# QKV projection, paged attention and low-rank adapter layers over 64 sequences

A Trainium2 kernel in raw Bass, and a series of changes to it. Each change is traced through the code, then its result is given.

`build` runs `project`, `attend` and `finish` in turn over one eight-bank PSUM tensor `ps`, and hands data between them through the DRAM tensors in `scratch`. In `attend`, SP loads keys, queries and new V rows into two-parity buffers, Act and DVE split the operands and form the softmax, and PE runs `score`, `turn_probs` and `weigh` for 64 sequences of eight key heads. For each sequence Pool's `gather` fills `v` in two halves: four copies put the new rows from `v_new` into the diagonal blocks of the fifth key tile, which DVE zeroed once, and four indirect DMAs fetch the cached rows. Explicit semaphores order all of this: `weigh` waits on `v_loaded[half]` and `v_new_placed[half]`, and its `group_done` lets `gather` refill that half.

## The inputs

The reference program's inputs, by name, type and shape:

~~~text
x: float32 [64, 32, 512]
itok_Bx16_0_63: int32 [64, 16]
itok_B_207_1644: int32 [64]
itok_B_6_15: int32 [64]
itok_B_3_7: int32 [64]
itok_B_0_23: int32 [64]
L0_cond_Wq: float32 [4096, 512]
L0_cond_Wk: float32 [1024, 512]
L0_cond_Wv: float32 [1024, 512]
L0_cond_Wo: float32 [512, 4096]
L0_cond_q_norm_w: float32 [128]
L0_cond_k_norm_w: float32 [128]
L0_cond_k_cache: float32 [64, 32, 8, 128]
L0_cond_v_cache: float32 [64, 32, 8, 128]
L1_cond_base_weight: float32 [512, 512]
L1_cond_base_bias: float32 [512]
L1_cond_lora_A_w: float32 [32, 16, 512]
L1_cond_lora_B_w: float32 [32, 512, 16]
L2_cond_A: float32 [8, 512, 16]
L2_cond_B: float32 [8, 16, 512]
L3_cond_W: float32 [512, 512]
L3_cond_b: float32 [512]
L3_cond_lora_As: float32 [32, 512, 16]
L3_cond_lora_Bs: float32 [32, 16, 512]
~~~

## The kernel

This version passes the check below. Parts that the changes do not touch are left out, as marked.

~~~python
from contextlib import ExitStack
import numpy as np
import concourse.bass as bass
from concourse import mybir
F32 = mybir.dt.float32
F32R = mybir.dt.float32r
I32 = mybir.dt.int32
ALU = mybir.AluOpType
ACT = mybir.ActivationFunctionType
P = 128
BATCH, SEQ, HID = 64, 32, 512
D, HQ, HK = 128, 32, 8
REP = HQ // HK
PAGES, PSIZE, NPP = 64, 32, 16
CACHED = NPP * PSIZE
KEYS = CACHED + SEQ
TOKENS = BATCH * SEQ
TILES = TOKENS // P
BPT = P // SEQ
KT = HID // P
CH = 512
HPC = CH // D
V_CHUNKS = HK * D // CH
K_CHUNKS = HK * D // CH
Q_CHUNKS = HQ * D // CH
THETA, EPS = 10000.0, 1e-6
SCALE = 1.0 / float(np.sqrt(D))
MASKED = 1e30
RANK = 16
LORA_SCALE = 2.0
PI_BELOW = float(np.nextafter(np.float32(np.pi), np.float32(0)))
# ... lines 32 to 34 left out
ANGLE_STEPS = 9
TABLE_STEPS = 20
def wait(eng, sem, count):
    if isinstance(count, int) and count <= 0:
        return
    eng.wait_ge(sem, count)
def wait_all(eng, passed, *waits):
    for sem, count in waits:
        wait(eng, sem, count)
    eng.sem_inc(passed, 1)
def build_identity(eng, ident, ready):
    eng.memset(ident[:, :], 0.0).then_inc(ready, 1)
    eng.wait_ge(ready, 1)
    eng.affine_select(out=ident[:, :], in_=ident[:, :], compare_op=ALU.not_equal, fill=1.0,
                      base=0, pattern=[[-1, P]], channel_multiplier=1).then_inc(ready, 1)
def project(nc, ps, a, scratch):
    with ExitStack() as ctx:
        def sb(name, shape, dt=F32):
            return ctx.enter_context(nc.sbuf_tensor("p_" + name, shape, dt))
        def sem(name):
            return ctx.enter_context(nc.semaphore("p_" + name))
# ... lines 56 to 83 left out
        vout = sb("vout", [P, 2, CH])
        kout = sb("kout", [P, 2, BPT, HPC, SEQ])
        qout_h = sb("qout_h", [P, 2, BPT, HPC, SEQ], F32R)
        qout_l = sb("qout_l", [P, 2, BPT, HPC, SEQ], F32R)
        consts_loaded = sem("consts_loaded")
        x_loaded = sem("x_loaded")
# ... lines 90 to 114 left out
        PAIR = 2 * TILES
        V_UNITS = V_CHUNKS * TILES
        K_UNITS = K_CHUNKS * TILES
        PAIRS = (V_CHUNKS + K_CHUNKS + Q_CHUNKS) // 2
        N_ROT = (PAIRS - 1) * PAIR
        LAG = 2
        block = ctx.enter_context(nc.Block())
        def over_pairs(eng, body):
            for pair in range(3):
                body(pair, pair)
            with eng.Fori(3, PAIRS) as pair:
                body(pair, 3)
        def rot_kind(pair_kind, n):
            kind = pair_kind + (n // PAIR)
            return None if kind < 1 else "k" if kind == 1 else "q"
        @block.sync
        def _(sp):
            def load_w(chunk, par):
                wait(sp, w_lo_ready, KT * (chunk - 1))
                sp.dma_start(wraw[:, par, :, :], a["w_all"][chunk] if isinstance(chunk, int)
                             else a["w_all"][bass.ds(chunk, 1), :, :, :].rearrange("a p k n -> p (a k) n"))\
                  .then_inc(w_loaded[par], 16)
            load_w(0, 0)
            for quarter in range(4):
                wait(sp, x_lo_ready, quarter)
                sp.dma_start(xstage[:, :, :], a["xT"][:, quarter, :, :]).then_inc(x_loaded, 16)
                if quarter == 0:
                    load_w(1, 1)
            def store(pair, n, kind):
                r = PAIR * (pair - 1) + n
                par, t, c = n % 2, n % TILES, (n % PAIR) // TILES
                seqs = slice(BPT * t, BPT * t + BPT)
                if kind == "k":
                    wait(sp, k_copied, r + 1)
                    dst = scratch["k"][seqs, :, HPC * c:HPC * c + HPC, :]
                    sp.dma_start(dst.rearrange("b d h s -> d b (h s)"),
                                 kout[:, par, :, :, :].rearrange("d b h s -> d b (h s)")).then_inc(stored[par], 16)
                    return
                head = (2 * (pair - 2) + n // TILES) * HPC
                if not isinstance(head, int):
                    head = sp.snap(head)
                for name, src, done in (("qh", qout_h, q_hi_copied), ("ql", qout_l, q_lo_copied)):
                    wait(sp, done, r - K_UNITS + 1)
                    dst = scratch[name][seqs, :, bass.ds(head, HPC), :]
                    sp.dma_start(dst.rearrange("b d h s -> d b (h s)"),
                                 src[:, par, :, :, :].bitcast(F32).rearrange("d b h s -> d b (h s)"))\
                      .then_inc(stored[par], 16)
            def body(pair, kind):
                for n in range(PAIR):
                    t, c = n % TILES, n // TILES
                    if t == 0 and kind * 2 + c >= 1:
                        chunk = 2 * pair + c + 1
                        if not isinstance(pair, int):
                            chunk = sp.snap(chunk)
                        load_w(chunk, (c + 1) % 2)
                    if kind == 0:
                        wait(sp, v_copied, n + 1)
                        sp.dma_start(scratch["v"][P * t:P * t + P, CH * c:CH * c + CH], vout[:, n % 2, :])\
                          .then_inc(v_stored[n % 2], 16)
                    m = n - LAG
                    if rot_kind(kind, m):
                        store(pair, m, rot_kind(kind, m))
            over_pairs(sp, body)
            for m in range(-LAG, 0):
                store(PAIRS, m, "q")
            for par in range(2):
                sp.wait_ge(v_stored[par], 16 * V_UNITS // 2)
                sp.wait_ge(stored[par], 16 * K_UNITS // 2 + 32 * (N_ROT - K_UNITS) // 2)
            sp.wait_ge(w_loaded[0], 16 * (PAIRS + 1))
        @block.gpsimd
        def _(pool):
            pool.dma_start(pos_i[:, :], a["seqlen_by_tile"]).then_inc(consts_loaded, 16)
            pool.dma_start(row_in_seq[:, :], a["row_in_seq"]).then_inc(consts_loaded, 16)
            pool.dma_start(inv_freq[:, :], a["inv_freq"]).then_inc(consts_loaded, 16)
            pool.dma_start(norm_w[:, 0, :], a["k_norm"]).then_inc(consts_loaded, 16)
            pool.dma_start(norm_w[:, 1, :], a["q_norm"]).then_inc(consts_loaded, 16)
            build_identity(pool, ident, ident_ready)
            pool.memset(minus_half[:, :], -0.5).then_inc(pool_step, 1)
            def body(pair, kind):
                if kind == 0:
                    return
                side = 0 if kind == 1 else 1
                for n in range(PAIR):
                    r, par, t = PAIR * (pair - 1) + n, n % 2, n % TILES
                    wait(pool, proj_ready, r + 1)
                    wait(pool, rotated_ready, r - 1)
                    if kind == 1 and n == 0:
                        pool.wait_ge(table_step, TABLE_STEPS)
                    swapped = proj[:, par, :, :].rearrange("p h (a c) -> p h a c", a=2)[:, :, ::-1, :]
                    pool.tensor_tensor(by_sin[:, par, :, :].rearrange("p h (a c) -> p h a c", a=2), swapped,
                                       sin_w[:, side, t:t + 1, :].rearrange("p o (a c) -> p o a c", a=2)
                                       .to_broadcast([P, HPC, 2, D // 2]), ALU.mult).then_inc(by_sin_ready, 1)
                    pool.wait_ge(table_step, TABLE_STEPS)
                    pool.wait_ge(ss_ready, r + 1)
                    pool.tensor_scalar(mean_sq[:, par, :], ss[:, par, :], 1.0 / D, EPS, ALU.mult, ALU.add)\
                        .then_inc(pool_step, 1)
                    pool.wait_ge(pool_step, r + 2)
                    wait(pool, normed_ready, r - 1)
                    pool.tensor_tensor(rinv[:, par, :], mean_sq[:, par, :], minus_half[:, :], ALU.pow)\
                        .then_inc(rinv_ready, 1)
            over_pairs(pool, body)
        @block.scalar
        def _(act):
            def split_next(pair, n):
                t, c = n % TILES, n // TILES
                if t % 3 == 0 and 3 <= t <= 12:
                    kt, par = t // 3 - 1, (c + 1) % 2
                    act.wait_ge(w_loaded[par], 16 * (pair + 1 + c))
                    wait(act, mm_done, PAIR * pair + TILES * c)
                    act.copy(wh[:, par, kt, :], wraw[:, par, kt, :]).then_inc(w_hi_ready, 1)
# ... lines 225 to 230 left out
            def sines():
                act.wait_ge(table_step, ANGLE_STEPS)
                act.activation(sine[:, :, :], angle[:, :, :], ACT.Sin).then_inc(sines_ready, 1)
                act.activation(cosine, angle[:, :, :], ACT.Sin, scale=0.5).then_inc(sines_ready, 1)
            def turned_out(pair, n, kind):
                r, par = PAIR * (pair - 1) + n, n % 2
                src = ps[:, 4 + par, :].rearrange("d (h b s) -> d b h s", h=HPC, b=BPT)
                act.wait_ge(turned, r + 1)
                if kind == "k":
                    wait(act, stored[par], 16 * ((r // 2)))
                    act.copy(kout[:, par, :, :, :], src).then_inc(k_copied, 1)
                else:
                    before = 16 * (K_UNITS // 2) + 32 * (PAIR // 2) * (pair - 2) + 32 * (n // 2)
                    wait(act, stored[par], before)
                    act.copy(qout_h[:, par, :, :, :], src).then_inc(q_hi_copied, 1)
            def body(pair, kind):
                for n in range(PAIR):
# ... lines 248 to 274 left out
        def _(dve):
# ... lines 276 to 291 left out
            def step(instruction):
                nonlocal done
                instruction.then_inc(table_step, 1)
                done += 1
                dve.wait_ge(table_step, done)
# ... lines 297 to 328 left out
            def lo_out(pair, n, kind):
                if kind == "k":
                    return
                r, par = PAIR * (pair - 1) + n, n % 2
                src = ps[:, 4 + par, :].rearrange("d (h b s) -> d b h s", h=HPC, b=BPT)
                wait(dve, q_hi_copied, r - K_UNITS + 1)
                dve.tensor_tensor(qout_l[:, par, :, :, :], src, qout_h[:, par, :, :, :].bitcast(F32), ALU.subtract)\
                   .then_inc(q_lo_copied, 1)
            def body(pair, kind):
# ... lines 338 to 363 left out
        def _(pe):
            pe.wait_ge(ident_ready, 2)
            def turn(pair, n, kind):
                r, par = PAIR * (pair - 1) + n, n % 2
                pe.wait_ge(normed_ready, r + 1)
                if isinstance(r, int) and r < K_UNITS + 2:
                    wait(pe, k_copied, r - 1)
                else:
                    wait(pe, q_lo_copied, r - K_UNITS - 1)
                for h in range(HPC):
                    last = pe.transpose(ps[:, 4 + par, P * h:P * h + P], normed[:, par, h, :], ident[:, :])
                last.then_inc(turned, 1)
            def body(pair, kind):
                for n in range(PAIR):
                    g, t, c = PAIR * pair + n, n % TILES, n // TILES
                    if t == 0:
                        pe.wait_ge(w_lo_ready, KT * (2 * pair + c + 1))
                    if kind == 0 and c == 0 and t % 4 == 0:
                        pe.wait_ge(x_lo_ready, t // 4 + 1)
                    if kind == 0 or (kind == 1 and n < 4):
                        wait(pe, v_copied, g - 3)
                    else:
                        wait(pe, ss_ready, g - V_UNITS - 3)
                    cols = slice(P * (t % 4), P * (t % 4) + P)
                    for kt in range(KT):
                        for x_part, w_part in ((xh, wh), (xl, wh), (xh, wl)):
                            last = pe.matmul(ps[:, n % 4, :], x_part[:, t // 4, kt, cols], w_part[:, c, kt, :],
                                             start=(kt == 0 and x_part is xh and w_part is wh),
                                             stop=(kt == KT - 1 and w_part is wl))
                    last.then_inc(mm_done, 1)
                    m = n - LAG
                    if rot_kind(kind, m):
                        turn(pair, m, rot_kind(kind, m))
            over_pairs(pe, body)
            for m in range(-LAG, 0):
                turn(PAIRS, m, "q")
def attend(nc, ps, a, scratch):
    with ExitStack() as ctx:
        def sb(name, shape, dt=F32):
            return ctx.enter_context(nc.sbuf_tensor("a_" + name, shape, dt))
        def sem(name):
            return ctx.enter_context(nc.semaphore("a_" + name))
        RING = 4
        KEY_TILES = CACHED // P + 1
        HALF_HEADS = HK // 2
        HALF = HALF_HEADS * D
        GATHERS = KEY_TILES - 1
        HALVES = HK // HALF_HEADS
        SLOTS = 4
        HALF_KEYS = KEYS // 2
        SETUP_STEPS = 3
        OUT_BANK = 6
        def turn_bank(n, new=False):
            return 4 + (n + n // HALF_HEADS + new) % 2
        CACHE_PARTS = 4
        kcache = sb("kcache", [P, PAGES, HK, PSIZE])
        kraw = sb("kraw", [P, 2, NPP + 1, HK, PSIZE])
        khi = sb("khi", [P, RING, KEYS], F32R)
        klo = sb("klo", [P, RING, KEYS], F32R)
        qhi = sb("qhi", [P, 2, HQ * SEQ], F32R)
        qlo = sb("qlo", [P, 2, HQ * SEQ], F32R)
        v = sb("v", [P, 2, KEY_TILES, HALF])
        v_new = sb("v_new", [P, 2, HALVES, D])
        key_pos = sb("key_pos", [P, KEYS])
        mask = sb("mask", [P, 2, KEYS])
        seqlen_i = sb("seqlen_i", [P, BATCH], I32)
        seqlen = sb("seqlen", [P, BATCH])
        page_of_row = sb("page_of_row", [P, BATCH * GATHERS], I32)
        half_row = sb("half_row", [P, 2])
        vrow = sb("vrow", [P, 2, BATCH * GATHERS], I32)
        vrow_now = sb("vrow_now", [P, 2, 2, GATHERS], I32)
        scores = sb("scores", [P, 2, KEYS])
        nmax = sb("nmax", [P, 2])
        probs = sb("probs", [P, SLOTS, KEYS])
        probs_new = sb("probs_new", [P, 2, HALF_HEADS, SEQ])
        sums = sb("sums", [P, 4])
        rsum = sb("rsum", [P, 4])
        probsT = sb("probsT", [P, 2, GATHERS, P])
        probsT_new = sb("probsT_new", [P, 2, P])
        oT = sb("oT", [P, 2, HK, REP * SEQ])
        ident = sb("ident", [P, P])
        consts_loaded = sem("consts_loaded")
        kcache_loaded = sem("kcache_loaded")
        kraw_loaded = [sem("kraw_loaded0"), sem("kraw_loaded1")]
        q_loaded = [sem("q_loaded0"), sem("q_loaded1")]
        v_loaded = [sem("v_loaded0"), sem("v_loaded1")]
        v_new_loaded = [sem("v_new_loaded0"), sem("v_new_loaded1")]
        v_new_placed = [sem("v_new_placed0"), sem("v_new_placed1")]
        o_stored = [sem("o_stored0"), sem("o_stored1")]
        pool_passed = sem("pool_passed")
        dve_passed = sem("dve_passed")
        ident_ready = sem("ident_ready")
        key_pos_ready = sem("key_pos_ready")
        zeroed = sem("zeroed")
        setup_done = sem("setup_done")
        vrow_now_ready = sem("vrow_now_ready")
        mask_ready = sem("mask_ready")
        k_hi_ready = sem("k_hi_ready")
        k_lo_ready = sem("k_lo_ready")
        qk_done = sem("qk_done")
        scores_masked = sem("scores_masked")
        probs_ready = sem("probs_ready")
        probs_turned = sem("probs_turned")
        probsT_ready = sem("probsT_ready")
        new_turned = sem("new_turned")
        probsT_new_ready = sem("probsT_new_ready")
# ... lines 470 to 475 left out
        PAIR = 2 * HK
        UNITS = BATCH * HK
# ... lines 478 to 486 left out
        def there(i, n, total=UNITS):
            return not isinstance(i, int) or 0 <= PAIR * i + n < total
        @block.sync
        def _(sp):
            page = [sp.alloc_register(f"page{j}") for j in range(NPP)]
            def load_keys(b, par, source):
                sp.load(page, a["block_table"][bass.ds(b, 1), :])
                wait(sp, k_lo_ready, HK * (b - 1))
                for j in range(NPP):
                    at = sp.snap(page[j], min_val=0, max_val=PAGES - 1)
                    sp.dma_start(kraw[:, par, j, :, :], source[:, bass.ds(at, 1), :, :])\
                      .then_inc(kraw_loaded[par], 16)
                sp.dma_start(kraw[:, par, NPP, :, :], scratch["k"][bass.ds(b, 1), :, :, :]
                             .rearrange("o d h s -> d (o h) s")).then_inc(kraw_loaded[par], 16)
            def load_q(b, par):
                wait(sp, qk_done, HK * (b - 1))
                for dst, name in ((qhi, "qh"), (qlo, "ql")):
                    sp.dma_start(dst[:, par, :].bitcast(F32), scratch[name][bass.ds(b, 1), :, :, :]
                                 .rearrange("o d h s -> d (o h s)")).then_inc(q_loaded[par], 16)
            def load_new_v(b, par):
                for half in range(HALVES):
                    wait(sp, v_new_placed[half], HALF_HEADS * (b - 1))
                for half in range(HALVES):
                    src = scratch["v"][bass.ds(SEQ * b, SEQ), HALF * half:HALF * half + HALF]
                    sp.dma_start(v_new[:, par, half, :], src.rearrange("s (h d) -> h s d", h=HALF_HEADS))\
                      .then_inc(v_new_loaded[par], 16)
            def store(b, par):
                sp.wait_ge(oT_ready, 2 * (b + 1))
                sp.dma_start(scratch["o"][bass.ds(b, 1), :, :, :].rearrange("o d h s -> d (o h s)"),
                             oT[:, par, :, :].rearrange("d h q -> d (h q)")).then_inc(o_stored[par], 16)
            def sequence(b, par):
                if not (isinstance(b, int) and b in (0, BATCH - 1)):
                    load_keys(b + 1, 1 - par, kcache)
                    load_q(b + 1, 1 - par)
                    load_new_v(b + 1, 1 - par)
                if not (isinstance(b, int) and b == 0):
                    store(b - 1, 1 - par)
            for b in range(2):
                load_keys(b, b, a["k_cacheT"])
                load_q(b, b)
                load_new_v(b, b)
            for part in range(CACHE_PARTS):
                pages = slice(PAGES // CACHE_PARTS * part, PAGES // CACHE_PARTS * (part + 1))
                sp.dma_start(kcache[:, pages, :, :], a["k_cacheT"][:, pages, :, :]).then_inc(kcache_loaded, 16)
            sp.wait_ge(kcache_loaded, 16 * CACHE_PARTS)
            sequence(0, 0)
            sequence(1, 1)
            with sp.Fori(1, BATCH // 2 - 1) as i:
                for par in range(2):
                    sequence(sp.snap(2 * i + par), par)
            sequence(BATCH - 2, 0)
            sequence(BATCH - 1, 1)
            store(BATCH - 1, 1)
            for par in range(2):
                sp.wait_ge(o_stored[par], 16 * BATCH // 2)
        @block.gpsimd
        def _(pool):
            pool.dma_start(seqlen_i[:, :], a["seqlen_all"]).then_inc(consts_loaded, 16)
            pool.dma_start(page_of_row[:, :], a["page_of_row"]).then_inc(consts_loaded, 16)
            pool.dma_start(half_row[:, :], a["half_row"]).then_inc(consts_loaded, 16)
            build_identity(pool, ident, ident_ready)
            pool.iota(key_pos[:, 0:CACHED], pattern=[[1, CACHED]], base=0, channel_multiplier=0,
                      allow_small_or_imprecise_dtypes=True).then_inc(key_pos_ready, 1)
            pool.memset(key_pos[:, CACHED:KEYS], -1.0).then_inc(key_pos_ready, 1)
            pool.wait_ge(setup_done, SETUP_STEPS)
            def gather(i, par):
                b = 2 * i + par
                if not isinstance(b, int):
                    b = pool.snap(b)
                for half in range(2):
                    wait(pool, v_loaded[half], 16 * GATHERS * (b - 1))
                pool.tensor_copy(vrow_now[:, par, :, :], vrow[:, :, bass.ds(GATHERS * b, GATHERS)])\
                    .then_inc(vrow_now_ready, 1)
                wait_all(pool, pool_passed, (vrow_now_ready, b + 1))
                for half in range(2):
                    wait_all(pool, pool_passed, (group_done, 2 * (b - 1) + half + 1))
                    wait_all(pool, pool_passed, (v_new_loaded[par], 16 * HALVES * (i + 1)),
                             (v_loaded[1 - half], 16 * GATHERS * (b + half)))
                    for h in range(HALF_HEADS):
                        rows, cols = slice(SEQ * h, SEQ * h + SEQ), slice(D * h, D * h + D)
                        pool.tensor_copy(v[rows, half, GATHERS, cols], v_new[rows, par, half, :])\
                            .then_inc(v_new_placed[half], 1)
                    wait_all(pool, pool_passed, (v_new_placed[half], HALF_HEADS * (b + 1)))
                    for j in range(GATHERS):
                        pool.indirect_dma_start(
                            v[:, half, j, :], None, a["v_rows"],
                            bass.IndirectOffsetOnAxis(ap=vrow_now[:, par, half, j:j + 1], axis=0))\
                            .then_inc(v_loaded[half], 16)
            pool.wait_ge(zeroed, 1)
            gather(0, 0)
            gather(0, 1)
            with pool.Fori(1, BATCH // 2) as i:
                for par in range(2):
                    gather(i, par)
        @block.scalar
        def _(act):
            def split_high(i, n):
                u, par = PAIR * i + n, n // HK
                if n % HK == 0:
                    act.wait_ge(kraw_loaded[par], 16 * (NPP + 1) * (i + 1))
                wait(act, qk_done, u - RING + 1)
                act.copy(khi[:, n % RING, :].rearrange("d (j s) -> d j s", s=PSIZE), kraw[:, par, :, n % HK, :])\
                   .then_inc(k_hi_ready, 1)
            def exponentials(i, n):
                u, par = PAIR * i + n, n % 2
                act.wait_ge(scores_masked, u + 1)
                wait(act, probs_turned, u - SLOTS + 1)
                wait(act, new_scaled, u - SLOTS + 1)
                wait(act, rsum_ready, u - 3)
                act.activation(probs[:, n % SLOTS, :], scores[:, par, :], ACT.Exp, bias=nmax[:, par:par + 1],
                               scale=-1.0, accum_out=sums[:, n % 4:n % 4 + 1]).then_inc(probs_ready, 1)
            def turned_out(i, n):
                u, par = PAIR * i + n, n % 2
                act.wait_ge(probs_turned, u + 1)
                wait(act, pv_done, u - 1)
                act.copy(probsT[:, par, :, :].rearrange("k j q -> k (j q)"), ps[:, turn_bank(n), :])\
                   .then_inc(probsT_ready, 1)
                if n % HALF_HEADS == HALF_HEADS - 1:
                    group, g_par = (PAIR // HALF_HEADS) * i + n // HALF_HEADS, (n // HALF_HEADS) % 2
                    act.wait_ge(new_turned, group + 1)
                    wait(act, group_done, group - 1)
                    act.copy(probsT_new[:, g_par, :], ps[:, turn_bank(n, True), 0:P]).then_inc(probsT_new_ready, 1)
            def step(i, n):
                if there(i, n - 5):
                    turned_out(i, n - 5)
                if there(i, n - 3):
                    exponentials(i, n - 3)
                if there(i, n):
                    split_high(i, n)
            over_units(act, step, 5)
        @block.vector
        def _(dve):
            dve.memset(v[:, :, GATHERS, :], 0.0).then_inc(zeroed, 1)
            dve.wait_ge(consts_loaded, 48)
            dve.tensor_copy(seqlen[:, :], seqlen_i[:, :]).then_inc(setup_done, 1)
# ... lines 622 to 626 left out
            def make_mask(i, n):
                b, par = 2 * i + n // HK, n // HK
                dve.tensor_scalar(mask[:, par, :], key_pos[:, :], seqlen[:, bass.ds(b, 1)], MASKED,
                                  ALU.is_ge, ALU.mult).then_inc(mask_ready, 1)
            def split_low(i, n):
# ... lines 632 to 646 left out
            def invert_sum(i, n):
                u = PAIR * i + n
                dve.wait_ge(probs_ready, u + 1)
                dve.reciprocal(rsum[:, n % 4:n % 4 + 1], sums[:, n % 4:n % 4 + 1]).then_inc(rsum_ready, 1)
            def scale(i, n):
                u = PAIR * i + n
                dve.wait_ge(rsum_ready, u + 1)
                dve.tensor_scalar(probs[:, n % SLOTS, 0:CACHED], probs[:, n % SLOTS, 0:CACHED],
                                  rsum[:, n % 4:n % 4 + 1], None, ALU.mult).then_inc(probs_scaled, 1)
                group, place = (PAIR // HALF_HEADS) * i + n // HALF_HEADS, n % HALF_HEADS
                if place == 0:
                    wait(dve, new_turned, group - 1)
                dve.tensor_scalar(probs_new[:, (n // HALF_HEADS) % 2, place, :], probs[:, n % SLOTS, CACHED:KEYS],
                                  rsum[:, n % 4:n % 4 + 1], None, ALU.mult).then_inc(new_scaled, 1)
            def group_out(i, n):
                group, b_par = (PAIR // HALF_HEADS) * i + n // HALF_HEADS, (n // HK) % 2
                half = (n % HK) // HALF_HEADS
                if half == 0:
                    wait(dve, o_stored[b_par], 16 * (i + n // PAIR))
                dve.wait_ge(group_done, group + 1)
                dve.tensor_copy(oT[:, b_par, HALF_HEADS * half:HALF_HEADS * (half + 1), :].rearrange("d h q -> d (h q)"),
                                ps[:, OUT_BANK + half, :]).then_inc(oT_ready, 1)
            def step(i, n):
# ... lines 670 to 677 left out
                if there(i, n - 1):
                    split_low(i, n - 1)
                if there(i, n - 6) and (n - 6) % HALF_HEADS == HALF_HEADS - 1:
                    group_out(i, n - 6)
            over_units(dve, step, 6)
        @block.tensor
        def _(pe):
            pe.wait_ge(ident_ready, 2)
            def score(i, n):
# ... lines 687 to 690 left out
                wait(pe, scores_masked, u - 1)
                q_cols = slice(P * h, P * h + P)
                for part in range(2):
                    keys = slice(HALF_KEYS * part, HALF_KEYS * part + HALF_KEYS)
                    out = ps[:, 2 * par + part, 0:HALF_KEYS]
                    pe.matmul(out, qhi[:, b_par, q_cols], khi[:, n % RING, keys], start=True, stop=False)
# ... lines 697 to 699 left out
            def turn_probs(i, n):
                u, par = PAIR * i + n, n % 2
                pe.wait_ge(probs_scaled, u + 1)
                group, place = (PAIR // HALF_HEADS) * i + n // HALF_HEADS, n % HALF_HEADS
                if place == 1:
                    wait(pe, probsT_new_ready, group)
                else:
                    wait(pe, probsT_ready, u if place == 0 else u - 1)
                for j in range(GATHERS):
                    last = pe.transpose(ps[:, turn_bank(n), P * j:P * j + P], probs[:, n % SLOTS, P * j:P * j + P],
                                        ident[:, :])
                last.then_inc(probs_turned, 1)
                if place == HALF_HEADS - 1:
                    pe.wait_ge(new_scaled, u + 1)
                    wait(pe, probsT_ready, u)
                    pe.transpose(ps[:, turn_bank(n, True), 0:P], probs_new[:, (n // HALF_HEADS) % 2, :, :]
                                 .rearrange("q h s -> q (h s)"), ident[:, :]).then_inc(new_turned, 1)
            def weigh(i, n):
                u, par, half = PAIR * i + n, n % 2, (n % HK) // HALF_HEADS
                group, place = (PAIR // HALF_HEADS) * i + n // HALF_HEADS, n % HALF_HEADS
                if place == 0:
                    pe.wait_ge(v_loaded[half], 16 * GATHERS * (2 * i + n // HK + 1))
                    wait(pe, oT_ready, group - 1)
                pe.wait_ge(probsT_ready, u + 1)
                for j in range(GATHERS):
                    last = pe.matmul(ps[:, OUT_BANK + half, P * place:P * place + P],
                                     v[:, half, j, D * place:D * place + D], probsT[:, par, j, :],
                                     start=(place == 0 and j == 0), stop=False)
                last.then_inc(pv_done, 1)
                if place == HALF_HEADS - 1:
                    pe.wait_ge(v_new_placed[half], HALF_HEADS * (2 * i + n // HK + 1))
                    pe.wait_ge(probsT_new_ready, group + 1)
                    for h in range(HALF_HEADS):
                        last = pe.matmul(ps[:, OUT_BANK + half, P * h:P * h + P],
                                         v[:, half, GATHERS, D * h:D * h + D], probsT_new[:, half, :],
                                         start=False, stop=(h == HALF_HEADS - 1))
                    last.then_inc(group_done, 1)
            def step(i, n):
                if there(i, n):
                    score(i, n)
                if there(i, n - 2):
                    turn_probs(i, n - 2)
                if there(i, n - 3):
                    weigh(i, n - 3)
            over_units(pe, step, 3)
def finish(nc, ps, a, scratch, out):
    with ExitStack() as ctx:
        def sb(name, shape, dt=F32):
            return ctx.enter_context(nc.sbuf_tensor("f_" + name, shape, dt))
        def sem(name):
            return ctx.enter_context(nc.semaphore("f_" + name))
        QUARTER = HQ // 8
        CHUNKS = HQ // QUARTER
        G = BPT * RANK
        STAGES = 4
# ... lines 755 to 758 left out
        bwl = sb("bwl", [P, 2, KT, HID], F32R)
        o_raw = sb("o_raw", [P, 2, BPT, QUARTER, SEQ])
        oh = sb("oh", [P, 2, QUARTER, P], F32R)
        ol = sb("ol", [P, 2, QUARTER, P], F32R)
# ... lines 763 to 782 left out
        zeroed = sem("zeroed")
        pool_passed = sem("pool_passed")
        pe_passed = sem("pe_passed")
        ident_ready = sem("ident_ready")
# ... lines 787 to 807 left out
        PIECES = HQ + 2 * KT
        PIECES_PER_CHUNK = PIECES // CHUNKS
        def piece(p, high):
            if p < HQ:
                return (woh if high else wol)[:, p, :]
            return (bwh if high else bwl)[:, (p - HQ) // KT, p % KT, :]
        def pieces_of(t, c):
            return range(PIECES_PER_CHUNK * c, PIECES_PER_CHUNK * (c + 1)) if is_number(t, 0) else ()
        TURN_SLOT = {0: 0, 2: 1, 5: 2}
        HIDDEN_SLOT = {1: 0, 3: 1, 6: 2}
        END_SLOT = {1: 0, 4: 1, 6: 2}
        HAS_BASE = {0: 0, 2: 1}
        block = ctx.enter_context(nc.Block())
        def over_tiles(eng, tile):
            tile(0, 0)
            tile(1, 1)
            with eng.Fori(1, TILES // 2 - 1) as i:
                for par in range(2):
                    tile(eng.snap(2 * i + par), par)
            tile(TILES - 2, 0)
            tile(TILES - 1, 1)
        def is_number(t, number):
            return isinstance(t, int) and t == number
        def o_chunk(t, c):
            return scratch["o"][bass.ds(BPT * t, BPT), :, QUARTER * c:QUARTER * c + QUARTER, :]\
                .rearrange("b d h s -> d b (h s)")
        def as_loaded(buffer, par):
            return buffer[:, par, :, :, :].rearrange("d b h s -> d b (h s)")
        @block.sync
        def _(sp):
            for c in range(2):
                sp.dma_start(as_loaded(o_raw, c), o_chunk(0, c)).then_inc(o_loaded[c], 16)
            def tile(t, par):
                for c in range(CHUNKS):
                    for p in pieces_of(t, c):
                        wait(sp, w_lo_ready, p - STAGES + 1)
                        src = a["woT"][:, p, :] if p < HQ else a["baseT"][:, (p - HQ) // KT, p % KT, :]
                        sp.dma_start(stage[:, p % STAGES, :], src).then_inc(stage_loaded[p % STAGES], 16)
                    if not (is_number(t, TILES - 1) and c + 2 >= CHUNKS):
                        sp.wait_ge(o_lo_ready, CHUNKS * t + c + 1)
                        ahead = (t, c + 2) if c + 2 < CHUNKS else (t + 1, c + 2 - CHUNKS)
                        sp.dma_start(as_loaded(o_raw, c % 2), o_chunk(*ahead)).then_inc(o_loaded[c % 2], 16)
                    if c == 3:
                        wait(sp, x1_ready, t)
                        sp.dma_start(x_in[:, :], a["x"][bass.ds(P * t, P), :]).then_inc(x_loaded, 16)
                if is_number(t, 0):
                    sp.wait_ge(zeroed, 4)
                    for layer, name in ((0, "bias1"), (2, "bias3")):
                        sp.dma_start(up[G:G + 1, layer, :], a[name]).then_inc(bias_loaded, 16)
                else:
                    put(t - 1)
            def put(t):
                sp.wait_ge(x_ready, 3 * (t + 1))
                sp.dma_start(out[bass.ds(P * t, P), :], x_now[:, 1, :]).then_inc(out_stored, 16)
            over_tiles(sp, tile)
            put(TILES - 1)
            sp.wait_ge(out_stored, 16 * TILES)
        @block.gpsimd
        def _(pool):
            pool.dma_start(adapter[:, :, :], a["adapter_by_tile"]).then_inc(consts_loaded, 16)
            pool.dma_start(rank_row[:, :], a["rank_row"]).then_inc(consts_loaded, 16)
            pool.dma_start(own[:, :], a["own"]).then_inc(own_ready, 16)
            build_identity(pool, ident, ident_ready)
            pool.wait_ge(row_ready, 1)
            def gather(t, par):
                for layer in range(3):
                    wait(pool, adapters_loaded[layer], 32 * (t - 1))
                pool.tensor_copy(row_now[:, par, :], row[:, :, bass.ds(t, 1)].rearrange("g l o -> g (l o)"))\
                    .then_inc(row_now_ready, 1)
                wait_all(pool, pool_passed, (row_now_ready, t + 1))
                for layer in range(3):
                    wait_all(pool, pool_passed, (layer_done, 3 * (t - 1) + layer + 1))
                    for dst, name in ((down, "down"), (up, "up")):
                        pool.indirect_dma_start(
                            dst[0:G, layer, :], None, a[f"{name}{layer + 1}"],
                            bass.IndirectOffsetOnAxis(ap=row_now[:, par, layer:layer + 1], axis=0))\
                            .then_inc(adapters_loaded[layer], 16)
            over_tiles(pool, gather)
        @block.scalar
        def _(act):
            def split_high(t, c):
                n, par = CHUNKS * t + c, c % 2
                act.wait_ge(o_loaded[par], 16 * (CHUNKS // 2 * t + c // 2 + 1))
                wait(act, o_used, n - 1)
                act.copy(oh[:, par, :, :].rearrange("d h (b s) -> d h b s", b=BPT),
                         o_raw[:, par, :, :, :].rearrange("d b h s -> d h b s")).then_inc(o_hi_ready, 1)
            def chain(t, c):
                if c in TURN_SLOT:
                    k = 3 * t + TURN_SLOT[c]
                    turned = ps[:, 2, :].rearrange("i (k r) -> i k r", k=KT)
                    act.wait_ge(x_turned, k + 1)
                    wait(act, layer_done, k)
                    if TURN_SLOT[c] in HAS_BASE:
                        act.copy(xTh[:, :, :], turned).then_inc(xTh_ready, 1)
                    act.copy(xT[:, :, :], turned).then_inc(xT_ready, 1)
                    act.wait_ge(down_turned, k + 1)
                    act.copy(downT[:, :, :], ps[:, 3, 0:KT * G].rearrange("i (k g) -> i k g", k=KT))\
                       .then_inc(downT_ready, 1)
            def tile(t, par):
                for c in range(CHUNKS):
                    for p in pieces_of(t, c):
                        act.wait_ge(stage_loaded[p % STAGES], 16 * (p // STAGES + 1))
                        act.copy(piece(p, True), stage[:, p % STAGES, :]).then_inc(w_hi_ready, 1)
                    if c + 1 < CHUNKS:
                        split_high(t, c + 1)
                    elif not is_number(t, TILES - 1):
                        split_high(t + 1, 0)
                    if not is_number(t, 0):
                        chain(t - 1, c)
            split_high(0, 0)
            over_tiles(act, tile)
            for c in range(CHUNKS):
                chain(TILES - 1, c)
        @block.vector
        def _(dve):
# ... lines 923 to 964 left out
            def tile(t, par):
                for c in range(CHUNKS):
# ... lines 967 to 970 left out
                    if c + 1 < CHUNKS:
                        split_low(t, c + 1)
                    elif not is_number(t, TILES - 1):
                        split_low(t + 1, 0)
                    if not is_number(t, 0):
                        chain(t - 1, c)
                dve.wait_ge(x_loaded, 16 * (t + 1))
# ... lines 978 to 985 left out
        def _(pe):
# ... lines 987 to 1000 left out
            def chain(t, c):
# ... lines 1002 to 1037 left out
                if c in END_SLOT:
# ... lines 1039 to 1041 left out
                    pe.matmul(ps[:, 5 + layer, :], hidden[:, :], up[:, layer, :],
                              start=(layer not in HAS_BASE), stop=True).then_inc(layer_done, 1)
            def tile(t, par):
                for c in range(CHUNKS):
                    project_chunk(t, par, c)
                    if is_number(t, 1) and c == 0:
                        pe.wait_ge(w_lo_ready, PIECES)
                        pe.wait_ge(bias_loaded, 32)
                    if not is_number(t, 0):
                        chain(t - 1, c)
            over_tiles(pe, tile)
            for c in range(CHUNKS):
                chain(TILES - 1, c)
def build(nc, a, out):
    scratch = {
        "k": nc.dram_tensor("k_scratch", (BATCH, D, HK, SEQ), F32, kind="Internal").ap(),
        "v": nc.dram_tensor("v_scratch", (TOKENS, HK * D), F32, kind="Internal").ap(),
        "qh": nc.dram_tensor("qh_scratch", (BATCH, D, HQ, SEQ), F32, kind="Internal").ap(),
        "ql": nc.dram_tensor("ql_scratch", (BATCH, D, HQ, SEQ), F32, kind="Internal").ap(),
        "o": nc.dram_tensor("o_scratch", (BATCH, D, HQ, SEQ), F32, kind="Internal").ap(),
    }
    with nc.psum_tensor("banks", [P, 8, 512], F32) as ps:
        project(nc, ps, a, scratch)
        attend(nc, ps, a, scratch)
        finish(nc, ps, a, scratch, out)
# ... lines 1067 to 1070 left out
    def by_k(w):
        return w.T.reshape(KT, P, -1).transpose(1, 0, 2)
# ... lines 1073 to 1109 left out
def kernel(**inputs):
# ... lines 1111 to 1114 left out
    for name, value in lay_out(**{k: np.asarray(v) for k, v in inputs.items()}).items():
        arrays[f"in_{name}"] = value = np.ascontiguousarray(value)
        aps[name] = nc.dram_tensor(f"in_{name}", value.shape, mybir.dt.from_np(value.dtype),
                                   kind="ExternalInput").ap()
    out = nc.dram_tensor("out_x", (TOKENS, HID), F32, kind="ExternalOutput").ap()
# ... lines 1120 to 1123 left out
~~~

## The check

Each version is built for the chip and then run in the instruction-level simulator with its race detector on. The run must end, and the outputs must be finite and agree with the reference within bounds. A version can fail by a data race (a PSUM bank conflict among them), a semaphore race, a deadlock, NaN or inf, wrong values, a read of memory that it has not written, or a refusal by the build. The simulator fills memory that was never written with NaN and refuses most reads of bytes that still belong to an earlier tile.

## Change 1, to the kernel above

~~~diff
--- before.py
+++ after.py
@@ -560,18 +560,21 @@
                 wait_all(pool, pool_passed, (vrow_now_ready, b + 1))
                 for half in range(2):
                     wait_all(pool, pool_passed, (group_done, 2 * (b - 1) + half + 1))
-                    wait_all(pool, pool_passed, (v_new_loaded[par], 16 * HALVES * (i + 1)),
-                             (v_loaded[1 - half], 16 * GATHERS * (b + half)))
                     for h in range(HALF_HEADS):
-                        rows, cols = slice(SEQ * h, SEQ * h + SEQ), slice(D * h, D * h + D)
-                        pool.tensor_copy(v[rows, half, GATHERS, cols], v_new[rows, par, half, :])\
-                            .then_inc(v_new_placed[half], 1)
-                    wait_all(pool, pool_passed, (v_new_placed[half], HALF_HEADS * (b + 1)))
+                        cols = slice(D * h, D * h + D)
+                        pool.dma_start(v[SEQ * h:SEQ * h + SEQ, half, GATHERS, cols],
+                                       scratch["v"][bass.ds(SEQ * b, SEQ), HALF * half + D * h:HALF * half + D * h + D])\
+                            .then_inc(v_loaded[half], 16)
                     for j in range(GATHERS):
                         pool.indirect_dma_start(
                             v[:, half, j, :], None, a["v_rows"],
                             bass.IndirectOffsetOnAxis(ap=vrow_now[:, par, half, j:j + 1], axis=0))\
                             .then_inc(v_loaded[half], 16)
+                    wait_all(pool, pool_passed, (v_new_loaded[par], 16 * HALVES * (i + 1)))
+                    for h in range(HALF_HEADS):
+                        rows, cols = slice(SEQ * h, SEQ * h + SEQ), slice(D * h, D * h + D)
+                        pool.tensor_copy(v[rows, half, GATHERS, cols], v_new[rows, par, half, :])\
+                            .then_inc(v_new_placed[half], 1)
             pool.wait_ge(zeroed, 1)
             gather(0, 0)
             gather(0, 1)
~~~

The change places the new V rows with four `dma_start` calls from `scratch["v"]` counted on `v_loaded[half]`, and moves the `v_new` copies behind the gathers. Two things are to be checked: whether each `tensor_copy` into `v[rows, half, GATHERS, cols]` is ordered after the DMA writing those bytes, and whether the `16 * GATHERS` thresholds on `v_loaded` in `gather` and `weigh` cover every load they stand for.

In `gather(0, 0)`, half 0, Pool issues four `dma_start` calls, then four indirect gathers, then waits for `v_new_loaded[par]` at 32, then issues the copies. For h = 0 the DMA and the `tensor_copy` both write partitions 0 to 31, columns 0 to 127, of `v[:, 0, 4, :]`. `v_new_loaded[0]` reports SP's two loads into `v_new` and says nothing of Pool's DMA. Pool's only wait on `v_loaded[0]` is `16 * GATHERS * (b - 1)`, which is -64 at b = 0, so `wait` returns at once. A DMA is known to have landed only at its full semaphore increment. The copy can therefore write while the DMA still writes the same bytes, which is a data race.

Each half of a sequence now adds eight DMAs, 128, to `v_loaded[half]`, while `gather` and `weigh` still count `16 * GATHERS` = 64. `weigh` could pass with loads outstanding. That second fault lies further on: `weigh` also needs `probsT_ready`, behind `score`, `exponentials`, `scale` and the transposes, while beyond Pool's setup waits and `vrow_now_ready` the copy needs only the two `v_new` loads.

Verdict: it fails with a data race.

Result: the version failed with a data race.

~~~text
RaceCondition: Single-core race (core 0)
WRITE(a_v) without proper synchronization with prior op WRITE(a_v) that updates a_v_loaded0 to 16, but this WRITE only waited on a_v_loaded0 >= 0. The prior op is SDMA packets on SWDGE queue 0 (qPoolDynamic) engines 0,1,2,3,4,5,6,7,8,9,10,11,12,13,14,15 (#8 on engine 0).
Prior Instruction I-7937 :  PL DMACopy out=[dt.float32@a_v_set+2048:[[5120, 32], [1, 128]]] in=[dt.float32@v_scratch_set:[[1024, 32], [1, 128]]] queue=qPoolDynamic mode=Copy oob_is_err=True cce_op=AluOpType.bypass single_packet=False ant_dge_precooked=False  update:S[a_v_loaded0]+=16
Current Instruction I-7955 :  PL TensorCopy out=[dt.float32@a_v_set+2048:[[5120, 32], [1, 128]]] in=[dt.float32@a_v_new_set:[[512, 32], [1, 128]]]  update:S[a_v_new_placed0]++1
~~~

## Change 2, to the kernel above

~~~diff
--- before.py
+++ after.py
@@ -572,6 +572,11 @@
                             v[:, half, j, :], None, a["v_rows"],
                             bass.IndirectOffsetOnAxis(ap=vrow_now[:, par, half, j:j + 1], axis=0))\
                             .then_inc(v_loaded[half], 16)
+                    wait_all(pool, pool_passed, (v_new_loaded[par], 16 * HALVES * (i + 1)))
+                    for h in range(HALF_HEADS):
+                        rows, cols = slice(SEQ * h, SEQ * h + SEQ), slice(D * h, D * h + D)
+                        pool.tensor_copy(v[rows, half, GATHERS, cols], v_new[rows, par, half, :])\
+                            .then_inc(v_new_placed[half], 1)
             pool.wait_ge(zeroed, 1)
             gather(0, 0)
             gather(0, 1)
~~~

The change repeats, after the indirect gathers of each half, the wait on `v_new_loaded[par]` and the four copies from `v_new` into `v`, each incrementing `v_new_placed[half]`. Two things are to be checked: whether the `HALF_HEADS`-based thresholds on `v_new_placed` in `gather` and `load_new_v` match the increments per sequence, and whether `weigh` reads `v[:, half, GATHERS, :]` only after the last copy into it.

Each half of a sequence now adds eight to `v_new_placed[half]`, while the thresholds stay at four per sequence. At b = 1 the threshold 8 in `gather` is met by sequence 0 alone, and `load_new_v(2, 0)` may refill `v_new[:, 0]` at 4 while the second copies read it. `weigh` also passes at 4 for sequence 0, so its reads can meet the second copies' writes. Both places are faulty.

Pool's own stream breaks before them. In `gather(0, 0)`, half 0, the fourth `indirect_dma_start` reads its offsets in `vrow_now` on 128 partitions, Q7 core 2 taking 32 to 47. The repeated wait on `v_new_loaded[0]` has already passed. The copy for h = 1 has `rows` 32 to 63, and counted from the copy's own first row core 0 takes its first sixteen. The Trainium skill's "GPSIMD Engine Reference" states that consecutive Pool instructions are no barrier between cores, and Pool has not waited on `v_loaded[0]`. Two cores may read partitions 32 to 47 at once, which can corrupt data. `weigh` needs these same gathers landed, and `load_new_v(2, 0)` needs half 1's copies, so both come later.

Verdict: it fails with a data race.

Result: the version failed with a data race.

~~~text
RaceCondition: Serialization hazard (Pool instruction with Q7 core 2 reading SBUF partitions 32-47 then Pool instruction with Q7 core 0 reading SBUF partitions 32-47): the earlier instruction completes at semaphore $136 >= 64 and engine Pool has only waited for $136 >= 0 when the current instruction issues; two Q7 cores both reading, or both writing, the same 16 SBUF partitions at the same time can corrupt data and hang the Pool engine (seen on trn2 hardware). Make the Pool engine wait for the earlier instruction's completion before it issues the current one.
Earlier instruction:
[cut]
~~~

## Change 3, to the kernel above

~~~diff
--- before.py
+++ after.py
@@ -566,7 +566,6 @@
                         rows, cols = slice(SEQ * h, SEQ * h + SEQ), slice(D * h, D * h + D)
                         pool.tensor_copy(v[rows, half, GATHERS, cols], v_new[rows, par, half, :])\
                             .then_inc(v_new_placed[half], 1)
-                    wait_all(pool, pool_passed, (v_new_placed[half], HALF_HEADS * (b + 1)))
                     for j in range(GATHERS):
                         pool.indirect_dma_start(
                             v[:, half, j, :], None, a["v_rows"],
~~~

The change removes the wait in `gather` on `v_new_placed[half]` that stood between the four copies into `v` and the indirect gathers. Two things are to be checked: whether `weigh` and `load_new_v` are ordered after those copies by their own waits on `v_new_placed`, and whether the next sequence's copies into `v[rows, half, GATHERS, cols]` are ordered after the earlier copies and reads by the remaining waits.

`weigh` waits for `v_new_placed[half]` at `HALF_HEADS * (2 * i + n // HK + 1)` and `load_new_v` at `HALF_HEADS * (b - 1)`. Each half of a sequence still adds four. The first therefore covers that sequence's copies, and the second those of b - 2, the last readers of that parity of `v_new`.

The next sequence's copies stand behind `(group_done, 2 * (b - 1) + half + 1)`. PE raises it on the group's last matmul, after its own `v_new_placed` wait, so the earlier copies and reads are over. Both places hold.

There are also the copies against the gathers directly behind them. In `gather(0, 0)`, half 0, the copy for h = 1 reads `v_new` rows 32 to 63, and counted from the copy's own first row Q7 core 0 takes its first sixteen. The first `indirect_dma_start` reads its offsets in `vrow_now` on 128 partitions, core 2 taking 32 to 47. The Trainium skill's "GPSIMD Engine Reference" states that a core starts the next Pool instruction while others still work on the last. No wait separates the two, so cores 0 and 2 may read partitions 32 to 47 together, which can corrupt data and hang Pool.

Verdict: it fails with a data race.

Result: the version failed with a data race.

~~~text
RaceCondition: Serialization hazard (Pool instruction with Q7 core 0 reading SBUF partitions 32-47 then Pool instruction with Q7 core 2 reading SBUF partitions 32-47): the earlier instruction is Pool instruction #503 and engine Pool is only synchronized with Pool instructions through #501 when the current instruction issues; two Q7 cores both reading, or both writing, the same 16 SBUF partitions at the same time can corrupt data and hang the Pool engine (seen on trn2 hardware). Make the Pool engine wait for the earlier instruction's completion before it issues the current one.
Earlier instruction:
I-7940 :  PL TensorCopy out=[dt.float32@a_v_set+166016:[[5120, 32], [1, 128]]] in=[dt.float32@a_v_new_set+16384:[[512, 32], [1, 128]]]  update:S[a_v_new_placed0]++1
Current instruction:
[cut]
~~~
